# A change to a kernel

A Trainium2 kernel in raw Bass. Each change is traced through the code before it is run; then its result is given, and at the end why.

## The inputs

The reference program's inputs, by name, type and shape:

~~~text
x: float32 [16, 512, 256]
adj: int32 [16, 512, 512]
L0_gnn_Wq: float32 [256, 256]
L0_gnn_Wk: float32 [256, 256]
L0_gnn_Wv: float32 [256, 256]
L0_gnn_Wg: float32 [256, 512]
L0_gnn_bg: float32 [256]
L0_ffn_router_w: float32 [256, 8]
L0_ffn_Wg: float32 [8, 256, 512]
L0_ffn_Wu: float32 [8, 256, 512]
L0_ffn_Wd: float32 [8, 512, 256]
L0_ffn_Sg: float32 [256, 512]
L0_ffn_Su: float32 [256, 512]
L0_ffn_Sd: float32 [512, 256]
~~~

## The kernel

This version passes the check below. Parts that the changes do not touch are left out, as marked.

~~~python
from contextlib import ExitStack
import concourse.bass as bass
from concourse import mybir
P = 128
F32 = mybir.dt.float32
F32R = mybir.dt.float32r
BF16 = mybir.dt.bfloat16
I32 = mybir.dt.int32
U32 = mybir.dt.uint32
ALU = mybir.AluOpType
ACT = mybir.ActivationFunctionType
AX_X = mybir.AxisListType.X
# ... lines 13 to 16 left out
def attention_phase(nc, sems, x, adj, wqkv, wgate, bg, router_w, xn_dram, x1_dram, xs_dram, xg_dram,
                    ident, msum, region):
    NB, N, D = x.shape
    NT = N // P
# ... lines 21 to 25 left out
    E = router_w.shape[1]
# ... lines 27 to 31 left out
    with ctx:
# ... lines 33 to 36 left out
        banks = [ctx.enter_context(nc.psum_tensor(f"bank{i}", [P, 512], F32)) for i in range(8)]
# ... lines 38 to 41 left out
        G = banks[6:8]
# ... lines 43 to 50 left out
        gx = [sb(f"gx{s}", [P, NT, D]) for s in range(2)]
# ... lines 52 to 75 left out
        rw = sb("rw", [P, KF, E])
# ... lines 77 to 79 left out
        iota_i = sb("iota_i", [P, E], I32)
        iota_e = sb("iota_e", [P, E])
        tok_i = sb("tok_i", [P, NT], I32)
        onehot = sb("onehot", [P, 2 * NT, E], BF16)
        slot = sb("slot", [P, 2 * NT])
        start_e = sb("start_e", [P, E])
# ... lines 86 to 97 left out
        lg = sb("lg", [P, NT, E])
        mx8 = sb("mx8", [P, NT, 8])
        ix8 = sb("ix8", [P, NT, 8], U32)
        ef = sb("ef", [P, NT, 2])
        mb = sb("mb", [P, NT, E], BF16)
        msd = sb("msd", [P, E])
        posb = sb("posb", [P, NT, E])
        pick = sb("pick", [P, NT, 2, E])
        idx = sb("idx", [P, NT, 2], U32)
        dl = sb("dl", [P, NT])
        el = sb("el", [P, NT])
# ... lines 109 to 122 left out
        g_free = sem("g_free")
# ... lines 124 to 144 left out
        s_rt = sem("s_rt")
        s_el = sem("s_el")
# ... lines 147 to 150 left out
        s_held_pe, s_held_dve, s_held_pool, s_held_sp = (sem(f"s_held_{e}") for e in ("pe", "dve", "pool", "sp"))
        RT_MAX = NT
        RT_IX = RT_MAX + NT
        RT_EF = RT_IX + 1
        RT_OH = RT_EF + 1
        RT_MB = RT_OH + 1
        RT_DL = RT_MB + 1
        RT_MSD = RT_DL + 1
# ... lines 159 to 162 left out
        RT_PICK = RT_MS + 1
        RT_SLOT = RT_PICK + 1
        RT_IDX = RT_SLOT + 1
        RT = RT_IDX
        block = ctx.enter_context(nc.Block())
        x_t = x.rearrange("b (i p) d -> b p i d", p=P)
        adj_t = adj.rearrange("b (i p) n -> b p i n", p=P)
# ... lines 170 to 182 stand in the diff
            return G[(par * NU + ORDER.index(name)) % 2]
        def hi_index(b, name):
            return (b + 1) * len(HI) + HI.index(name)
        def iterations(eng, body):
            body(-1, 0, False, True, False)
            body(0, 1, True, True, False)
            body(1, 0, True, True, True)
            body(2, 1, True, True, True)
            with eng.Fori(1, (NB - 2) // 2) as i:
                body(i * 2 + 1, 0, True, True, True)
                body(i * 2 + 2, 1, True, True, True)
            body(NB - 1, 0, True, False, True)
            body(NB, 1, False, False, True)
        def ahead(b, h, att, pre):
            return (b, h + AHEAD, att) if h + AHEAD < NH else (b + 1, h + AHEAD - NH, pre)
        def behind(b, p, lag, att):
            if p >= lag:
                return b, p - lag, att
            before = att if not isinstance(b, int) else 0 < b <= NB
# ... lines 202 to 205 left out
        def _(sp):
# ... lines 207 to 212 left out
            sp.dma_start(bgt[:, :], bg.rearrange("(o d) -> o d", o=1).to_broadcast([P, D])).then_inc(s_w, 16)
            def body(b, par, att, pre, post):
                B = b + 1
                A = b - 1
                if pre:
                    if not isinstance(B, int) or B > 0:
                        sp.wait_ge(g_full, unit(b - 1, "P1") + 1)
# ... lines 220 to 225 left out
                if post:
# ... lines 227 to 233 left out
                for h in range(NH):
                    if h == 2 and pre:
# ... lines 236 to 238 left out
                                     xn[:, :, :]).then_inc(s_xnst, 16)
                    if h == 3 and pre:
                        sp.wait_ge(s_bias, B * 2 + 1)
                        sp.dma_start(adj_i[:, :, :], (adj_t[B] if isinstance(B, int) else
                                     adj_t[bass.ds(B, 1)].rearrange("o p i n -> p (o i) n"))[:, 2:4]).then_inc(s_adj, 16)
                    gb, gh, there = ahead(b, h, att, pre)
                    if there:
# ... lines 246 to 252 stand in the diff
                            sp.wait_ge(t_full, b * POS + r * NT + NT)
                            sp.nop().then_inc(s_held_sp, 1)
                        m, j = r // HPT, r % HPT
                        sp.wait_ge(g_free, unit(b, "K0" if m == 0 else "K1") + 1)
                        for rows, (a, c) in enumerate([(QH, KH), (QL, KH), (QH, KL)]):
                            sp.dma_start(f32(stack[DK * rows:DK * rows + DK, r, :, :]),
                                         f32(qk[DK * j:DK * j + DK, m, a:c + 1:c - a, :])).then_inc(s_ref[r], 16)
                    if h == 6 and post:
# ... lines 261 to 268 left out
            sp.wait_ge(s_st, NB * 32)
        @block.tensor
        def _(pe):
# ... lines 272 to 281 left out
            def do_unit(b, par, name):
                B, A = b + 1, b - 1
                o = bank(par, name)
                k = int(name[1])
                s = par
                if not (isinstance(b, int) and b == -1 and ORDER.index(name) == 0):
                    pe.wait_ge(g_free, unit(b, name) - 1)
# ... lines 289 to 291 left out
                elif name[0] in "QK":
                    pe.wait_ge(g_free, unit(b, "P1") + 1)
# ... lines 294 to 297 left out
                elif name[0] in "VG":
# ... lines 299 to 305 left out
                elif name[0] == "M":
# ... lines 307 to 313 left out
                elif name[0] == "C":
                    pe.wait_ge(s_norm, A * 6 + 6)
                    last = turn(o, c_tok, k)
                elif name[0] == "Z":
                    pe.wait_ge(g_free, unit(b, "C1") + 1)
# ... lines 319 to 324 left out
                elif name[0] == "X":
                    pe.wait_ge(s_xn2, A * NT + NT)
                    last = turn(o, xn2, k)
                elif name[0] == "L":
                    pe.wait_ge(g_free, unit(b, "X1") + 1)
                    zt = z[:, :, :].rearrange("p i d -> p (i d)")
                    for kf in range(KF):
                        last = pe.matmul(o[0:E, :], rw[:, kf, :], zt[:, N * kf:N * kf + N],
                                         start=kf == 0, stop=kf == KF - 1)
                elif name[0] == "T":
                    pe.wait_ge(g_free, unit(b, "L0") + 1)
                    pe.nop().then_inc(s_held_pe, 1)
                    lgt = diff[:, :, :].rearrange("p i d -> p (i d)")
# ... lines 338 to 344 stand in the diff
                            pe.matmul(o[:, E * i:E * i + E], ones_b[:, :], mb[:, j, :], start=False, stop=False)
                        last = pe.matmul(o[:, E * i:E * i + E], ones_b[:, :], msum[:, :], start=False, stop=True)
                last.then_inc(g_full, 1)
            def body(b, par, att, pre, post):
                here = 1 - par
                for h in range(NH):
                    for t in range(NT):
                        p = h * NT + t
                        if att:
# ... lines 354 to 356 left out
                            if p == 0:
                                pe.wait_ge(g_free, unit(b - 1, "M1") + 1)
# ... lines 359 to 365 left out
                        gb, gh, there = ahead(b, h, att, pre)
                        if there:
                            g5 = (gb * NH + gh) * (NT + 1)
                            first = isinstance(gb, int) and gb == 0 and gh == 0
                            for i in {0: [0, 1], 1: [2, 3]}.get(t, []):
# ... lines 371 to 374 left out
                                pe.matmul(S[(gh * (NT + 1) + i) % 2][:, :], stack[0:SR, gh, 0, P * i:P * i + P],
                                          stack[0:SR, gh, 1, :], start=True, stop=True).then_inc(s_full, 1)
                            if t == NT - 1:
                                pe.wait_ge(s_mcol, (gb * NH + gh) * 2 + 2)
                                pe.wait_ge(s_done, g5 + NT - 1)
                                pe.transpose(S[(gh * (NT + 1) + NT) % 2][0:2 * NT, 0:P],
                                             mcol[:, gh % 2, :, :].rearrange("p t i -> p (t i)"),
# ... lines 382 to 388 stand in the diff
                                pe.nop().then_inc(g_full, 1)
                        eb, ep, was = behind(b, p, LAG, att)
                        if was:
                            eh, et = ep // NT, ep % NT
                            vs = v[here if ep <= p else par]
                            if ep == 0:
                                pe.wait_ge(g_free, unit(eb - 1, "V1") + 1)
# ... lines 396 to 402 left out
                        eb, ep, was = behind(b, p, 2 * NT, att)
                        if was and t == 0:
                            eh = ep // NT
                            pe.wait_ge(s_ct, eb * NH + eh + 1)
                            pe.wait_ge(b_free, eb * NH + eh)
                            for i in range(NT):
                                last = pe.transpose(BT[:, VW * i:VW * i + 2 * DK + 1],
                                                    ct[eh % 2][0:2 * DK + 1, P * i:P * i + P],
# ... lines 411 to 416 stand in the diff
            zf = z[:, :, :].rearrange("p i d -> p (i d)")
            df = diff[:, :, :].rearrange("p i d -> p (i d)")
            act.activation(wqkv_h[:, 0, :], zf[:, 0:3 * D], ACT.Copy).then_inc(s_set, 1)
            act.activation(wqkv_h[:, 1, :], df[:, 0:3 * D], ACT.Copy).then_inc(s_set, 1)
            act.activation(wg_h[:, :, :], x1[:, :, :], ACT.Copy).then_inc(s_set, 1)
            def evacuate(b, par, name):
                B, A = b + 1, b - 1
                o = bank(par, name)
                k = int(name[1])
                act.wait_ge(g_full, unit(b, name) + 1)
                if name[0] in "MXLT":
                    act.wait_ge(g_free, unit(b, name))
                if name[0] == "P":
                    act.activation(xt_h[:, k, :], o[:, :], ACT.Copy).then_inc(g_hi, 1)
                elif name[0] in "QK":
                    if name == "Q0":
# ... lines 433 to 435 left out
                elif name[0] == "V":
                    if att_before(b):
                        act.wait_ge(pv, b * POS)
                    act.activation(v[par][:, 2 * k:2 * k + 2, :, 0:DK].rearrange("p i h d -> p (i h) d"),
                                   o[:, :].rearrange("p (j d) -> p j d", d=DK), ACT.Copy).then_inc(g_hi, 1)
                elif name[0] == "M":
                    if att_before(b):
                        act.wait_ge(t_full, b * POS)
                    act.activation(bias_t[par][:, 2 * k:2 * k + 2, :], o[:, :].bitcast(BF16).rearrange(
                        "p (i n) -> p i n", n=N), ACT.Copy).then_inc(g_free, 1)
                elif name[0] == "C":
                    act.activation(ct_h[:, k, :], o[:, :], ACT.Copy).then_inc(g_hi, 1)
                elif name[0] == "X":
                    act.wait_ge(s_mix, A * 2 + 1)
                    act.activation(zf[:, N * k:N * k + N], o[:, :], ACT.Copy).then_inc(g_free, 1)
                elif name[0] == "L":
                    act.wait_ge(s_mix, A * 2 + 2)
                    act.activation(df[0:E, 0:N], o[0:E, :], ACT.Copy).then_inc(g_free, 1)
                elif name[0] == "T":
# ... lines 455 to 460 stand in the diff
                A = b - 1
                for h in range(NH):
                    for t in range(NT):
                        p = h * NT + t
                        if p - 1 in UNITS:
# ... lines 466 to 472 stand in the diff
                                if name in HI:
                                    act.wait_ge(g_hi, hi_index(b, name))
                                else:
                                    act.wait_ge(g_free, unit(b, name))
                                act.nop().then_inc(g_hi if name in HI else g_free, 1)
                        if att:
                            n = b * POS + p
# ... lines 480 to 482 left out
                            act.activation(pf[p % 4][:, :], T[p % 2][:, :], ACT.Exp, scale=SCALE).then_inc(p_exp, 1)
                        eb, ep, was = behind(b, p, 1, att)
                        if was and ep % 2 == 1:
                            n = eb * POS + ep
                            act.wait_ge(p_exp, n + 1)
                            act.wait_ge(p_hi, n)
                            if not isinstance(eb, int) or eb > 0 or ep >= 4:
                                act.wait_ge(pv, n - 3)
                            act.activation(ph[ep % 4][:, :], pf[ep % 4][:, :], ACT.Copy).then_inc(p_hi, 1)
# ... lines 492 to 500 stand in the diff
                            act.wait_ge(pv, eb * POS + eh * NT + NT)
                            if not (isinstance(eb, int) and eb == 0 and eh < 2):
                                act.wait_ge(b_full, eb * NH + eh - 1)
                            act.activation(ct[eh % 2][0:2 * DK + 1, :], C[0:2 * DK + 1, :], ACT.Copy).then_inc(s_ct, 1)
                        eb, ep, was = behind(b, p, 2 * NT + 1, att)
                        if was and t == 1:
                            eh = ep // NT
                            act.wait_ge(b_full, eb * NH + eh + 1)
                            if eh % 4 == 0:
                                act.wait_ge(s_norm, eb * 6)
                            act.activation(cb[:, eh, :, 0:2 * DK + 1],
# ... lines 512 to 517 stand in the diff
            df = diff[:, :, :].rearrange("p i d -> p (i d)")
            dve.memset(f32(stack[SR:SR + 2, :, 1, :]), 1.0).then_inc(s_set, 1)
            for s in range(2):
                for i in range(NT):
                    dve.memset(f32(v[s][:, i, :, 2 * DK:2 * DK + 2]), 1.0).then_inc(s_set, 1)
            dve.memset(msum[:, :], 0.0).then_inc(s_rt0, 1)
            dve.wait_ge(s_const, 9)
            dve.tensor_scalar(xn2[:, :, WT], tok_i[:, :], -float(N), None, ALU.add).then_inc(s_rt0, 1)
            dve.tensor_copy(iota_e[:, :], iota_i[:, :]).then_inc(s_rt0, 1)
            dve.wait_ge(s_rt0, 3)
            dve.tensor_scalar(start_e[:, :], iota_e[:, :], float(region), None, ALU.mult).then_inc(s_rt0, 1)
            dve.wait_ge(s_set, 12)
            dve.tensor_tensor(wqkv_l[:, 0, :], zf[:, 0:3 * D], f32(wqkv_h[:, 0, :]), ALU.subtract).then_inc(s_lo, 1)
            dve.tensor_tensor(wqkv_l[:, 1, :], df[:, 0:3 * D], f32(wqkv_h[:, 1, :]), ALU.subtract).then_inc(s_lo, 1)
            dve.tensor_tensor(wg_l[:, :, :], x1[:, :, :], f32(wg_h[:, :, :]), ALU.subtract).then_inc(s_lo, 1)
            dve.wait_ge(s_lo, 3)
            dve.wait_ge(s_rt0, 4)
            dve.nop().then_inc(s_set, 2)
            def low(b, par, name):
                B, A = b + 1, b - 1
                o = bank(par, name)
                k = int(name[1])
                if name[0] in "PQKVC":
                    dve.wait_ge(g_hi, hi_index(b, name) + 1)
                else:
                    dve.wait_ge(g_full, unit(b, name) + 1)
                dve.wait_ge(g_free, unit(b, name))
                if name[0] == "P":
                    dve.tensor_tensor(xt_l[:, k, :], o[:, :], f32(xt_h[:, k, :]), ALU.subtract).then_inc(g_free, 1)
                elif name[0] in "QK":
                    hi, lo = (QH, QL) if name[0] == "Q" else (KH, KL)
                    dve.tensor_tensor(qk[:, k, lo, :], o[:, :], f32(qk[:, k, hi, :]), ALU.subtract).then_inc(g_free, 1)
                elif name[0] == "V":
                    vv = v[par][:, 2 * k:2 * k + 2, :, :]
                    dve.tensor_tensor(vv[:, :, :, DK:2 * DK].rearrange("p i h d -> p (i h) d"),
                                      o[:, :].rearrange("p (j d) -> p j d", d=DK),
                                      f32(vv[:, :, :, 0:DK].rearrange("p i h d -> p (i h) d")),
                                      ALU.subtract).then_inc(g_free, 1)
# ... lines 556 to 562 stand in the diff
                    dve.wait_ge(s_rt, A * RT)
                    dve.tensor_tensor(z[:, 2 * k:2 * k + 2, :], o[:, :].rearrange("p (i d) -> p i d", d=D),
                                      gx[par][:, 2 * k:2 * k + 2, :], ALU.add).then_inc(g_free, 1)
                elif name[0] == "R":
                    dve.tensor_tensor(posb[:, :, :], o[:, 0:NT * E].rearrange("p (i e) -> p i e", e=E),
                                      start_e[:, :].rearrange("p (o e) -> p o e", o=1).to_broadcast([P, NT, E]),
                                      ALU.add).then_inc(g_free, 1)
            def skip(b, name):
                if name in HI:
                    dve.wait_ge(g_hi, hi_index(b, name) + 1)
                else:
                    dve.wait_ge(g_full, unit(b, name) + 1)
                dve.wait_ge(g_free, unit(b, name))
                dve.nop().then_inc(g_free, 1)
# ... lines 577 to 580 left out
            def variance(st, m, va, s, base):
                dve.wait_ge(s, base + NT)
                dve.nop().then_inc(s_held_dve, 1)
# ... lines 584 to 586 left out
                dve.tensor_scalar(va[:, :], m[:, :, 1], LN_EPS, None, ALU.add).then_inc(s, 1)
            def normalise(half, b):
                hs = slice(4 * half, 4 * half + 4)
                base = b * 6 + 3 * half
                dve.wait_ge(b_free, b * NH + 4 * half + 4)
                dve.wait_ge(s_norm, base)
                dve.reciprocal(rden[:, hs, :], cb[:, hs, :, 2 * DK]).then_inc(s_norm, 1)
                cv = c_tok[:, :, :].rearrange("p i (h d) -> p h i d", d=DK)[:, hs]
                dve.tensor_tensor(cv, cb[:, hs, :, 0:DK], cb[:, hs, :, DK:2 * DK], ALU.add).then_inc(s_norm, 1)
# ... lines 596 to 603 stand in the diff
                dve.wait_ge(s_scat, A * 16 * 2 * NT)
                dve.tensor_scalar(ea[:, :], el[:, :], 1.0, None, ALU.add).then_inc(s_rt, 1)
                dve.wait_ge(s_rt, rt + RT_EA)
                dve.reciprocal(wv[:, :, 0], ea[:, :]).then_inc(s_rt, 1)
                dve.wait_ge(s_rt, rt + RT_W0)
# ... lines 609 to 614 stand in the diff
                dve.wait_ge(g_free, unit(b, "R0") + 1)
                oh = onehot[:, :, :].rearrange("p (i k) e -> p i k e", k=2)
                dve.tensor_tensor(pick[:, :, :, :], oh, posb[:, :, :].rearrange("p i (o e) -> p i o e", o=1)
                                  .to_broadcast([P, NT, 2, E]), ALU.mult).then_inc(s_rt, 1)
                dve.wait_ge(s_rt, rt + RT_PICK)
                sv = slot[:, :]
                dve.tensor_reduce(sv, pick[:, :, :, :].rearrange("p i k e -> p (i k) e"), AX_X,
                                  ALU.add).then_inc(s_rt, 1)
                dve.wait_ge(s_rt, rt + RT_SLOT)
                dve.tensor_copy(idx[:, :, :].rearrange("p i k -> p (i k)"), sv).then_inc(s_rt, 1)
            def body(b, par, att, pre, post):
                B, A = b + 1, b - 1
# ... lines 627 to 644 stand in the diff
                            dve.wait_ge(p_exp, n + 1)
                            dve.wait_ge(p_hi, n)
                            if not isinstance(eb, int) or eb > 0 or ep >= 4:
                                dve.wait_ge(pv, n - 3)
                            dve.tensor_copy(ph[ep % 4][:, :], pf[ep % 4][:, :]).then_inc(p_hi, 1)
                        gb, gh, there = ahead(b, h, att, pre)
                        if there:
                            gg = gb * NH + gh
                            slot2 = gh % 2
                            bq = bias_q[par if gh < AHEAD and h + AHEAD >= NH else 1 - par]
                            for i in {0: [0, 1], 1: [2, 3]}.get(t, []):
# ... lines 656 to 661 left out
                                dve.nop().then_inc(s_held_dve, 1)
                                dve.tensor_tensor_reduce(o[:, :], o[:, :], bq[:, i, :], 1.0, 3.0 * MASKED,
                                                         ALU.add, ALU.max, mx[:, slot2, i:i + 1]).then_inc(s_done, 1)
                            if t == 2:
# ... lines 666 to 672 left out
                                dve.scalar_tensor_tensor(out=mc[:, 1, :], in0=mx[:, slot2, :], scalar=-1.0,
                                                         in1=mc[:, 0, :], op0=ALU.mult,
                                                         op1=ALU.subtract).then_inc(s_mcol, 1)
                            if t == 3:
                                dve.wait_ge(s_full, gg * (NT + 1) + NT + 1)
                                if not (isinstance(gb, int) and gb == 0 and gh < 4):
                                    fb = gb if gh >= 4 else gb - 1
# ... lines 680 to 692 stand in the diff
                                                  ALU.subtract, ALU.mult).then_inc(s_xn, 1)
                        if p == 6 and ((0 < b <= NB) if isinstance(b, int) else True):
                            normalise(1, A)
                        if p == 24 and att:
                            if post:
                                dve.wait_ge(s_d, A * 2 + 2)
                                dve.wait_ge(g_full, unit(b, "C1") + 1)
                            normalise(0, b)
                        if pre and p in (11, 14):
# ... lines 702 to 705 left out
                            dve.tensor_scalar(bias_q[par][:, 2 * k:2 * k + 2, :], adj_i[:, :, :], 0.0, MASKED,
                                              ALU.is_equal, ALU.mult).then_inc(s_bias, 1)
                        if post and p == 17:
                            dve.wait_ge(s_z, A + 1)
                            dve.wait_ge(s_d, A * 2 + 2)
                            dve.scalar_tensor_tensor(out=df[:, :], in0=zf[:, :], scalar=1.0, in1=df[:, :],
                                                     op0=ALU.add, op1=ALU.mult).then_inc(s_mix, 1)
                        if post and p == 18:
                            dve.wait_ge(s_mix, A * 2 + 1)
                            x1f = x1[:, :, :].rearrange("p i d -> p (i d)")
                            dve.scalar_tensor_tensor(out=x1f, in0=df[:, :], scalar=0.5, in1=x1f,
                                                     op0=ALU.mult, op1=ALU.add).then_inc(s_mix, 1)
                        if post and p == 19:
                            dve.wait_ge(s_mix, A * 2 + 2)
                            statistics(x1, stats2, s_stat2, A * (2 * NT + 1))
                        if post and p == 20:
                            dve.wait_ge(s_xn2, A * NT)
                            variance(stats2, mv2, vr2, s_stat2, A * (2 * NT + 1))
                        if post and p == 22:
                            dve.wait_ge(s_rstd2, A + 1)
                            dve.wait_ge(s_scat, A * 16 * 2 * NT)
                            dve.wait_ge(s_st, A * 32)
# ... lines 728 to 763 stand in the diff
                pool.memset(m[:, :], 0.0).then_inc(s_const, 1)
            pool.memset(below[:, :], 1.0).then_inc(s_const, 1)
            pool.memset(ones_b[:, :], 1.0).then_inc(s_const, 1)
            pool.memset(mhalf[:, :], -0.5).then_inc(s_half, 1)
            pool.wait_ge(s_const, 4)
            for m in (ident, ident_b):
                pool.affine_select(out=m[:, :], in_=m[:, :], compare_op=ALU.not_equal, fill=1.0, base=0,
# ... lines 771 to 773 left out
            pool.iota(iota_i[:, :], [[1, E]], base=0, channel_multiplier=0).then_inc(s_const, 1)
            pool.iota(tok_i[:, :], [[P, NT]], base=0, channel_multiplier=1).then_inc(s_const, 1)
            pool.wait_ge(s_half, 1)
            def scatter(A, j):
                if j == 0:
                    pool.wait_ge(s_rt, A * RT + RT_IDX)
                    pool.nop().then_inc(s_held_pool, 1)
                i, k = j // 2, j % 2
                pool.indirect_dma_start(
                    out=xg_dram, out_offset=bass.IndirectOffsetOnAxis(ap=idx[:, i, k:k + 1], axis=0),
                    in_=xn2[:, i, :], in_offset=None).then_inc(s_scat, 16)
            def body(b, par, att, pre, post):
                B, A = b + 1, b - 1
# ... lines 787 to 793 stand in the diff
                    if post and p in (13, 15):
                        pool.wait_ge(s_norm, A * 6 + 6)
                        pool.wait_ge(s_xp, A * 32 + 32)
                        if p == 13:
                            pool.wait_ge(g_free, (b) * NU)
                            pool.tensor_tensor(diff[:, :, :], xnp[:, :, :], c_tok[:, :, :], ALU.subtract).then_inc(s_d, 1)
                        else:
                            pool.wait_ge(s_st, A * 32)
                            pool.wait_ge(s_xn2, A * NT)
                            pool.tensor_tensor(x1[:, :, :], xp[:, :, :], c_tok[:, :, :], ALU.add).then_inc(s_d, 1)
                    if post and p == 21:
                        pool.wait_ge(s_stat2, A * (2 * NT + 1) + 2 * NT + 1)
                        pool.tensor_tensor(rstd2[:, :], vr2[:, :], mhalf[:, :], ALU.pow).then_inc(s_rstd2, 1)
                    if att:
# ... lines 808 to 811 left out
                        pool.tensor_tensor(pl[p % 4][:, :], pf[p % 4][:, :], f32(ph[p % 4][:, :]),
                                           ALU.subtract).then_inc(p_lo, 1)
            iterations(pool, body)
            for j in range(2 * NT):
                scatter(NB - 1, j)
            pool.wait_ge(s_scat, NB * 2 * NT * 16)
def ffn_phase(nc, sems, w_dram, xs_dram, x1_dram, xg_dram, out, ident, msum, nb, region, experts, inter):
    D = out.shape[1]
# ... lines 820 to 822 left out
    NT = BLOCK // P
# ... lines 824 to 835 left out
    with ctx:
# ... lines 837 to 840 left out
        banks = [ctx.enter_context(nc.psum_tensor(f"fbank{i}", [P, 512], F32)) for i in range(8)]
# ... lines 842 to 866 left out
        ef = sb("eft", [P, experts])
# ... lines 868 to 913 left out
        s_held_dve, s_held_pool, s_held_sp = (sem(f"f_held_{e}") for e in ("dve", "pool", "sp"))
# ... lines 915 to 937 left out
        def _(pool):
            pool.memset(fones[:, :], 1.0).then_inc(s_k, 1)
            pool.memset(pad[:, :, :], 0.0).then_inc(s_k, 1)
            def low(s, part, before):
                pool.wait_ge(s_wh, before + part + 1)
                c = slice(CH * part, CH * part + CH)
                pool.tensor_tensor(wl[s][:, c], raw[s][:, c], f32(wh[s][:, c]), ALU.subtract).then_inc(s_wl, 1)
            for part in range(3):
                low(SW, part, 0)
# ... lines 947 to 957 left out
            def add(n, s, first):
# ... lines 959 to 966 left out
                pool.nop().then_inc(s_held_pool, 1)
                for i in range(NT):
                    pool.indirect_dma_start(
                        out=out, out_offset=bass.IndirectOffsetOnAxis(ap=ix[s][:, i:i + 1], axis=0),
                        in_=yb[s][:, i, :], in_offset=None, compute_op=ALU.add).then_inc(s_acc, 16)
            def body(n, s, shared, before, after):
                if after is False:
                    for part in range(3):
                        low(1 - s, part, parts(n + 1, False))
                if before is False:
                    add(n - 1, 1 - s, isinstance(n, int) and n == SH + 1)
            blocks(pool, body)
            add(NBLK - 1, (NBLK - 1) % 2, False)
            pool.wait_ge(s_acc, NR * NT * 16)
        @block.sync
        def _(sp):
# ... lines 983 to 1008 left out
            def body(n, s, shared, before, after):
# ... lines 1010 to 1019 left out
                if after is not None:
                    sp.wait_ge(x_full, (n - 1) * KF + KF)
                    sp.nop().then_inc(s_held_sp, 1)
                    if after:
                        load_shared(n + 1, 1 - s)
                    else:
# ... lines 1026 to 1028 left out
                        if not before:
                            sp.wait_ge(s_tk, (n - SH) * TK)
                            sp.nop().then_inc(s_held_sp, 1)
# ... lines 1032 to 1147 left out
        def _(dve):
# ... lines 1149 to 1153 left out
            def over(a, shape, pattern):
                return a.rearrange(pattern, o=1).to_broadcast(shape)
# ... lines 1156 to 1166 left out
            def low_x(n, s):
                for k in range(KF):
                    dve.wait_ge(x_hi, n * 2 + k + 1)
                    dve.tensor_tensor(xl[s][:, k, :], TB[k][:, :], f32(xh[s][:, k, :]), ALU.subtract).then_inc(x_lo, 1)
            def mul(n, s, m):
# ... lines 1172 to 1178 left out
                dve.tensor_tensor(al[s][:, m, :], am[m % 2][:, :], f32(ah[s][:, m, :]), ALU.subtract).then_inc(s_al, 1)
            def out_shared(n, s):
# ... lines 1181 to 1183 left out
                for j in range(2):
                    dve.wait_ge(y_full, n * 2 + j + 1)
                    dve.tensor_tensor(yb[s][:, 2 * j:2 * j + 2, :], OB[j][:, :].rearrange("p (i d) -> p i d", d=D),
                                      x1b[s][:, 2 * j:2 * j + 2, :], ALU.add).then_inc(s_y[j], 1)
            def take(n, s):
# ... lines 1189 to 1195 left out
                dve.nop().then_inc(s_held_dve, 1)
# ... lines 1197 to 1200 left out
                dve.scalar_tensor_tensor(out=wa[:, :], in0=xb[s][:, :, WE], scalar=own[:, 0:1], in1=xb[s][:, :, W0],
                                         op0=ALU.is_equal, op1=ALU.mult).then_inc(s_tk, 1)
# ... lines 1203 to 1205 left out
                dve.tensor_tensor(wt[s][:, :], wa[:, :], wb[:, :], ALU.add).then_inc(s_tk, 1)
            def tables():
                dve.wait_ge(s_k, 7)
                dve.tensor_copy(kf_[:, :], ki[:, :]).then_inc(s_k, 1)
                dve.tensor_copy(ef[:, :], ei[:, :]).then_inc(s_k, 1)
# ... lines 1211 to 1215 left out
                dve.tensor_scalar(est[:, :], ef[:, :], float(region), None, ALU.mult).then_inc(s_k, 1)
# ... lines 1217 to 1222 left out
                chain(dve.tensor_reduce(nblk[:, :], cmp[:, :, :], AX_X, ALU.add))
                chain(dve.tensor_tensor_scan(cum[:, :], ones_e[:, :], nblk[:, :], 0.0, ALU.mult, ALU.add))
                chain(dve.tensor_tensor(base[:, :], cum[:, :], nblk[:, :], ALU.subtract))
                chain(dve.scalar_tensor_tensor(out=shift[:, :], in0=base[:, :], scalar=float(BLOCK), in1=est[:, :],
                                               op0=ALU.mult, op1=ALU.subtract))
# ... lines 1228 to 1233 left out
                chain(dve.tensor_tensor(ge0[:, :, :], ge0[:, :, :], ge1[:, :, :], ALU.subtract))
                chain(dve.tensor_tensor(rows[:, :, :], over(jr[:, :], [P, NR, experts], "p (j o) -> p j o"),
                                        over(shift[:, :], [P, NR, experts], "p (o e) -> p o e"), ALU.subtract))
                dve.tensor_tensor(tstart[:, :], cnt[:, :], est[:, :], ALU.add).then_inc(s_k, 1)
                dve.tensor_scalar(trf[:, :], ge1[:, :, experts - 1], float(UNUSED), None, ALU.mult).then_inc(s_k, 1)
                chain(dve.tensor_tensor(rows[:, :, :], rows[:, :, :], ge0[:, :, :], ALU.mult))
                dve.tensor_tensor(ge1[:, :, :], ge0[:, :, :], over(ef[:, :], [P, NR, experts], "p (o e) -> p o e"),
                                  ALU.mult).then_inc(s_k, 1)
                dve.wait_ge(s_k, 19)
                dve.tensor_tensor(tofff[:, :, :], tofff[:, :, :],
                                  over(tstart[:, :], [P, experts, NT], "p (e o) -> p e o"), ALU.add).then_inc(s_k, 1)
                dve.tensor_reduce(tef[:, :], ge1[:, :, :], AX_X, ALU.add).then_inc(s_k, 1)
                chain(dve.tensor_reduce(jr[:, :], rows[:, :, :], AX_X, ALU.add))
                dve.wait_ge(s_k, 21)
                chain(dve.tensor_tensor(trf[:, :], trf[:, :], jr[:, :], ALU.add))
# ... lines 1249 to 1281 left out
def program(nc, x, adj, wqkv, wgate, bg, router_w, w_all, out):
# ... lines 1283 to 1288 left out
    xn_dram = nc.dram_tensor("xn_dram", (tokens, d), F32, kind="Internal").ap()
    x1_dram = nc.dram_tensor("x1_dram", (tokens, d), F32, kind="Internal").ap()
    xs_dram = nc.dram_tensor("xs_dram", (tokens, d), F32, kind="Internal").ap()
    xg_dram = nc.dram_tensor("xg_dram", (experts * region + BLOCK, XW), F32, kind="Internal").ap()
# ... lines 1293 to 1300 left out
def kernel(x, adj, L0_gnn_Wq, L0_gnn_Wk, L0_gnn_Wv, L0_gnn_Wg, L0_gnn_bg, L0_ffn_router_w,
# ... lines 1302 to 1321 left out
    for name, a in arrays.items():
        a = np.ascontiguousarray(a)
        in_map[f"in_{name}"] = a
        args.append(nc.dram_tensor(f"in_{name}", a.shape, mybir.dt.from_np(a.dtype), kind="ExternalInput").ap())
    nb, n, d = arrays["x"].shape
    out = nc.dram_tensor("out_x", (nb * n + BLOCK, d), F32, kind="ExternalOutput").ap()
# ... lines 1328 to 1330 left out
~~~

## The check

Each version is built for the chip and then run in the instruction-level simulator with its race detector on. The run must end, and the outputs must be finite and agree with the reference within bounds. A version can fail by a data race, a semaphore race, a deadlock, NaN or inf, wrong values, a read of memory that it has not written, or a refusal by the build. The simulator fills memory that was never written with NaN and refuses most reads of bytes that still belong to an earlier tile. The race detector takes semaphore waits and drains, with what follows from them, as order. Queue order serves between TensorE's matmuls and transposes, except in the row-tile case below; on another engine it does not order a compute instruction's write after an earlier compute instruction's read, whatever the distance. It also counts as data races, when nothing orders them, two engines on one PSUM bank and 32-partition quadrant, reads included; two matmuls from different row tiles of one tiling mode into one bank and quadrant; and two Pool instructions in which different Q7 cores both read or both write the same 16 partitions, the cores being counted from each operand's start partition. A wait on an engine's compute instruction covers its earlier compute instructions. Most reads of SBUF or PSUM bytes last written under another tensor's name are refused, padding included.

## Change 1, to the kernel above

~~~diff
--- before.py
+++ after.py
@@ -170,13 +170,17 @@
         xn_t = xn_dram.rearrange("(b i p) d -> b p i d", p=P, i=NT)
         x1_t = x1_dram.rearrange("(b i p) d -> b p i d", p=P, i=NT)
         xs_t = xs_dram.rearrange("(b i p) d -> b p i d", p=P, i=NT)
-        UNITS = {6: "P0", 7: "P1", 8: "C0", 9: "C1", 10: "Q0", 11: "K0", 12: "Z0", 13: "Z1",
-                 14: "Q1", 15: "K1", 16: "V0", 17: "V1", 18: "G0", 19: "M0", 20: "M1", 21: "G1",
-                 23: "X0", 24: "X1", 26: "L0", 28: "T0", 31: "R0"}
+        UNITS = {2: "R0", 3: "G0", 5: "G1", 8: "C0", 9: "C1", 10: "P0", 11: "P1", 12: "Z0", 13: "Z1",
+                 14: "Q0", 15: "K0", 17: "V0", 18: "Q1", 20: "K1", 21: "V1", 22: "M0", 23: "M1",
+                 24: "X0", 25: "X1", 27: "L0", 29: "T0"}
         ORDER = list(UNITS.values())
         NU = len(ORDER)
         HI = [u for u in ORDER if u[0] in "PQKVC"]
-        POST = "CZXLTR"
+        def has(b, name, att, pre, post):
+            kind = name[0]
+            return late(b) if kind == "R" else att if kind == "G" else post if kind in "CZXLT" else pre
+        def late(b):
+            return b >= 2 if isinstance(b, int) else True
         def unit(b, name):
             return (b + 1) * NU + ORDER.index(name)
         def bank(par, name):
@@ -246,7 +250,7 @@
                         sp.wait_ge(s_done, (gb * NH + gh) * (NT + 1) + NT + 1)
                         sp.dma_start(f32(stack[SR:SR + 2, gh, 0, :]).rearrange("t (i c) -> t i c", c=P),
                                      f32(row[:, gh % 4, :])).then_inc(s_row[gh], 16)
-                    for r in {3: [0, 1], 4: [2, 3], 5: [4], 6: [5, 6], 7: [7]}.get(h, []):
+                    for r in {4: [0, 1], 5: [2, 3], 6: [4, 5], 7: [6, 7]}.get(h, []):
                         if not pre:
                             continue
                         if att:
@@ -338,7 +342,7 @@
                     for i in range(NT):
                         last = pe.transpose(o[:, E * i:E * i + E], lgt[0:E, P * i:P * i + P], ident[0:E, 0:E])
                 elif name[0] == "R":
-                    pe.wait_ge(s_rt, A * RT + RT_MB)
+                    pe.wait_ge(s_rt, (b - 2) * RT + RT_MB)
                     for i in range(NT):
                         pe.matmul(o[:, E * i:E * i + E], below[:, :], mb[:, i, :], start=True, stop=False)
                         for j in range(i):
@@ -382,7 +386,7 @@
                                              ident[:, :]).then_inc(s_full, 1)
                         if p in UNITS:
                             name = UNITS[p]
-                            if (post if name[0] in POST else pre):
+                            if has(b, name, att, pre, post):
                                 do_unit(b, par, name)
                             else:
                                 pe.wait_ge(g_full, unit(b, name))
@@ -411,6 +415,7 @@
                                                     ident[0:2 * DK + 1, 0:2 * DK + 1])
                             last.then_inc(b_full, 1)
             iterations(pe, body)
+            do_unit(NB + 1, NB % 2, "R0")
         @block.scalar
         def _(act):
             act.wait_ge(s_w, 80)
@@ -455,6 +460,9 @@
                     act.wait_ge(s_rt, A * RT)
                     act.activation(lg[:, :, :], o[:, 0:NT * E].rearrange("p (i e) -> p i e", e=E),
                                    ACT.Copy).then_inc(g_free, 1)
+            def second_choice(A):
+                act.wait_ge(s_rt, A * RT + RT_DL)
+                act.activation(el[:, :], dl[:, :], ACT.Exp).then_inc(s_el, 1)
             def att_before(b):
                 return not isinstance(b, int) or b >= 1
             def body(b, par, att, pre, post):
@@ -466,7 +474,7 @@
                             name = UNITS[p - 1]
                             if name[0] in "ZGR":
                                 pass
-                            elif post if name[0] in POST else pre:
+                            elif has(b, name, att, pre, post):
                                 evacuate(b, par, name)
                             else:
                                 act.wait_ge(g_full, unit(b, name) + 1)
@@ -492,9 +500,8 @@
                         if p == 16 and post:
                             act.wait_ge(g_free, unit(b, "Z1") + 1)
                             act.activation(z[:, :, :], z[:, :, :], ACT.Tanh, scale=0.5).then_inc(s_z, 1)
-                        if p == 31 and post:
-                            act.wait_ge(s_rt, A * RT + RT_DL)
-                            act.activation(el[:, :], dl[:, :], ACT.Exp).then_inc(s_el, 1)
+                        if p == 2 and late(b):
+                            second_choice(b - 2)
                         eb, ep, was = behind(b, p, NT + LAG - 1, att)
                         if was and t == (NT + LAG - 1) % NT:
                             eh = ep // NT
@@ -512,6 +519,7 @@
                                            BT[:, 0:NT * VW].rearrange("p (i w) -> p i w", w=VW)[:, :, 0:2 * DK + 1],
                                            ACT.Copy).then_inc(b_free, 1)
             iterations(act, body)
+            second_choice(NB - 1)
         @block.vector
         def _(dve):
             zf = z[:, :, :].rearrange("p i d -> p (i d)")
@@ -556,7 +564,7 @@
                 elif name[0] == "C":
                     dve.tensor_tensor(ct_l[:, k, :], o[:, :], f32(ct_h[:, k, :]), ALU.subtract).then_inc(g_free, 1)
                 elif name[0] == "G":
-                    dve.tensor_tensor(gx[par][:, 2 * k:2 * k + 2, :], o[:, :].rearrange("p (i d) -> p i d", d=D),
+                    dve.tensor_tensor(gx[1 - par][:, 2 * k:2 * k + 2, :], o[:, :].rearrange("p (i d) -> p i d", d=D),
                                       bgt[:, :].rearrange("p (o d) -> p o d", o=1).to_broadcast([P, 2, D]),
                                       ALU.add).then_inc(g_free, 1)
                 elif name[0] == "Z":
@@ -596,8 +604,35 @@
                 dve.wait_ge(s_norm, base + 2)
                 dve.tensor_tensor(cv, cv, rden[:, hs, :].rearrange("p h (i o) -> p h i o", o=1)
                                   .to_broadcast([P, 4, NT, DK]), ALU.mult).then_inc(s_norm, 1)
-            def finish_routing(b, par):
-                A = b - 1
+            def choose(b, A):
+                rt = A * RT
+                dve.wait_ge(g_free, unit(b, "T0") + 1)
+                dve.wait_ge(s_rt, rt)
+                dve.nop().then_inc(s_held_dve, 1)
+                for i in range(NT):
+                    dve.max(mx8[:, i, :], lg[:, i, :]).then_inc(s_rt, 1)
+                dve.wait_ge(s_rt, rt + RT_MAX)
+                dve.nop().then_inc(s_held_dve, 1)
+                for i in range(NT):
+                    dve.max_index(ix8[:, i, :], mx8[:, i, :], lg[:, i, :]).then_inc(s_rt, 1)
+                dve.wait_ge(s_rt, rt + RT_IX)
+                dve.tensor_copy(ef[:, :, :], ix8[:, :, 0:2]).then_inc(s_rt, 1)
+            def mark(A):
+                rt = A * RT
+                dve.wait_ge(s_rt, rt + RT_EF)
+                oh = onehot[:, :, :]
+                dve.tensor_tensor(oh, ef[:, :, :].rearrange("p i (k o) -> p (i k) o", o=1)
+                                  .to_broadcast([P, 2 * NT, E]),
+                                  iota_e[:, :].rearrange("p (o e) -> p o e", o=1)
+                                  .to_broadcast([P, 2 * NT, E]), ALU.is_equal).then_inc(s_rt, 1)
+                dve.wait_ge(s_rt, rt + RT_OH)
+                ohk = oh.rearrange("p (i k) e -> p i k e", k=2)
+                dve.tensor_tensor(mb[:, :, :], ohk[:, :, 0, :], ohk[:, :, 1, :], ALU.add).then_inc(s_rt, 1)
+                dve.tensor_tensor(dl[:, :], mx8[:, :, 1], mx8[:, :, 0], ALU.subtract).then_inc(s_rt, 1)
+                dve.wait_ge(s_rt, rt + RT_MB)
+                dve.tensor_reduce(msd[:, :], mb[:, :, :].rearrange("p i e -> p e i"), AX_X,
+                                  ALU.add).then_inc(s_rt, 1)
+            def weigh(A):
                 rt = A * RT
                 wv = xn2[:, :, W0:W1 + 1]
                 dve.wait_ge(s_el, A + 1)
@@ -609,6 +644,8 @@
                 dve.tensor_copy(xn2[:, :, WE], ef[:, :, 0]).then_inc(s_rt, 1)
                 dve.tensor_scalar(xn2[:, :, WT], xn2[:, :, WT], float(N), None, ALU.add).then_inc(s_rt, 1)
                 dve.tensor_tensor(wv[:, :, 1], el[:, :], wv[:, :, 0], ALU.mult).then_inc(s_rt, 1)
+            def place(b, par):
+                rt = (b - 2) * RT
                 dve.wait_ge(g_full, unit(b, "R0") + 1)
                 low(b, par, "R0")
                 dve.tensor_tensor(msum[:, :], msum[:, :], msd[:, :], ALU.add).then_inc(s_rt, 1)
@@ -627,18 +664,12 @@
                 for h in range(NH):
                     for t in range(NT):
                         p = h * NT + t
-                        if p == 0 and (not isinstance(b, int) or b >= 0):
-                            if not isinstance(b, int) or b >= 2:
-                                finish_routing(b - 1, 1 - par)
-                            else:
-                                skip(b - 1, "R0")
-                        if p - 2 in UNITS and UNITS[p - 2][0] not in "R":
+                        if p - 2 in UNITS:
                             name = UNITS[p - 2]
-                            if name[0] in "PQKVCGZ":
-                                if post if name[0] in POST else pre:
-                                    low(b, par, name)
-                                else:
-                                    skip(b, name)
+                            if name[0] in "PQKVCGZ" and has(b, name, att, pre, post):
+                                low(b, par, name)
+                            elif name[0] in "PQKVCGZ" or (name == "R0" and not late(b)):
+                                skip(b, name)
                         eb, ep, was = behind(b, p, 1, att)
                         if was and ep % 2 == 0:
                             n = eb * POS + ep
@@ -680,13 +711,13 @@
                                     dve.wait_ge(s_row[(gh - 4) % NH], fb * 16 + 16)
                                 dve.tensor_copy(row[:, gh % 4, :], S[(gh * (NT + 1) + NT) % 2][0:2 * NT, 0:P]
                                                 ).then_inc(s_done, 1)
-                        if pre and p == 2:
+                        if pre and p == 4:
                             dve.wait_ge(s_x, B * 16 + 16)
                             statistics(xn, stats, s_stat, B * (2 * NT + 1))
-                        if pre and p == 3:
+                        if pre and p == 5:
                             dve.wait_ge(s_xn, B * NT)
                             variance(stats, mv, vr, s_stat, B * (2 * NT + 1))
-                        if pre and p == 5:
+                        if pre and p == 7:
                             dve.wait_ge(s_rstd, B + 1)
                             for i in range(NT):
                                 dve.tensor_scalar(xn[:, i, :], xn[:, i, :], mv[:, i, 0:1], rstd[:, i:i + 1],
@@ -728,36 +759,18 @@
                             for i in range(NT):
                                 dve.tensor_scalar(xn2[:, i, 0:D], x1[:, i, :], mv2[:, i, 0:1], rstd2[:, i:i + 1],
                                                   ALU.subtract, ALU.mult).then_inc(s_xn2, 1)
-                        if post and p == 29:
-                            rt = A * RT
-                            dve.wait_ge(g_free, unit(b, "T0") + 1)
-                            dve.wait_ge(s_rt, rt)
-                            dve.nop().then_inc(s_held_dve, 1)
-                            for i in range(NT):
-                                dve.max(mx8[:, i, :], lg[:, i, :]).then_inc(s_rt, 1)
-                            dve.wait_ge(s_rt, rt + RT_MAX)
-                            dve.nop().then_inc(s_held_dve, 1)
-                            for i in range(NT):
-                                dve.max_index(ix8[:, i, :], mx8[:, i, :], lg[:, i, :]).then_inc(s_rt, 1)
-                            dve.wait_ge(s_rt, rt + RT_IX)
-                            dve.tensor_copy(ef[:, :, :], ix8[:, :, 0:2]).then_inc(s_rt, 1)
-                        if post and p == 30:
-                            rt = A * RT
-                            dve.wait_ge(s_rt, rt + RT_EF)
-                            oh = onehot[:, :, :]
-                            dve.tensor_tensor(oh, ef[:, :, :].rearrange("p i (k o) -> p (i k) o", o=1)
-                                              .to_broadcast([P, 2 * NT, E]),
-                                              iota_e[:, :].rearrange("p (o e) -> p o e", o=1)
-                                              .to_broadcast([P, 2 * NT, E]), ALU.is_equal).then_inc(s_rt, 1)
-                            dve.wait_ge(s_rt, rt + RT_OH)
-                            ohk = oh.rearrange("p (i k) e -> p i k e", k=2)
-                            dve.tensor_tensor(mb[:, :, :], ohk[:, :, 0, :], ohk[:, :, 1, :], ALU.add).then_inc(s_rt, 1)
-                            dve.tensor_tensor(dl[:, :], mx8[:, :, 1], mx8[:, :, 0], ALU.subtract).then_inc(s_rt, 1)
-                            dve.wait_ge(s_rt, rt + RT_MB)
-                            dve.tensor_reduce(msd[:, :], mb[:, :, :].rearrange("p i e -> p e i"), AX_X,
-                                              ALU.add).then_inc(s_rt, 1)
+                        if post and p == 31:
+                            choose(b, A)
+                        if late(b) and p == 0:
+                            mark(b - 2)
+                        if late(b) and p == 2:
+                            weigh(b - 2)
+                        if late(b) and p == 3:
+                            place(b, par)
             iterations(dve, body)
-            finish_routing(NB, (NB + 1) % 2)
+            mark(NB - 1)
+            weigh(NB - 1)
+            place(NB + 1, NB % 2)
         @block.gpsimd
         def _(pool):
             for m in (ident, ident_b):
@@ -787,7 +800,7 @@
                 for p in range(POS):
                     if (b >= 2 if isinstance(b, int) else True) and 5 <= p < 5 + 2 * NT:
                         scatter(b - 2, p - 5)
-                    if pre and p == 4:
+                    if pre and p == 6:
                         pool.wait_ge(s_stat, B * (2 * NT + 1) + 2 * NT + 1)
                         pool.wait_ge(s_xn, B * NT)
                         pool.tensor_tensor(rstd[:, :], vr[:, :], mhalf[:, :], ALU.pow).then_inc(s_rstd, 1)
~~~

### Trace

1. Hunks in order.
   - `UNITS` is reordered; `has` and `late` replace `POST` (banks `G`, `g_full`, `g_free`, `g_hi`).
   - SP refreshes of `stack` move to heads 4 to 7 (`s_ref`).
   - PE "R" now waits on routing b-2, and a tail `do_unit(NB + 1, ...)` is added.
   - ACT `second_choice` moves from p 31 to p 2, with a tail call.
   - "G" writes `gx[1 - par]`.
   - `finish_routing` and the p 29/30 blocks become `choose`, `mark`, `weigh` and `place`.
   - DVE skip logic changes. Statistics, variance and normalisation move to p 4, 5, 7; Pool `rstd` moves to p 6.

2. Unit count. The new dictionary holds R0 G0 G1 C0 C1 P0 P1 Z0 Z1 Q0 K0 V0 Q1 K1 V1 M0 M1 X0 X1 L0 T0. That is 21, the old number and odd, so `(par * NU + index) % 2` still alternates across bodies: T0 in par 1 gives 41 % 2 = 1, and the next R0 in par 0 gives 0. The tail R0 has par `NB % 2` = 0 after `body(NB, 1, ...)`. Its unit is (NB+2)*21, exactly the count after bodies -1..NB.

3. Does every unit raise `g_full` and `g_free` once? In body -1, R0, G and C lack `has`. PE takes the skip, ACT passes R and G, and DVE skips G and C. R0 is skipped by `(name == "R0" and not late(b))` at p 4, before G0 at p 5. In body 2 `late` holds: `place` at p 3 frees R0 through `low`, and at p 4 neither branch fires. Body 1 skips. Body NB skips G since att is False. Each is freed once and in order. For C in body -1, ACT raises `g_hi` and DVE raises `g_free`.

4. Is G given the right x? G in body b at p 3 and 5 reads the `xt` that P0/P1 wrote in body b-1. PE waits `g_free >= unit(b, name) - 1`, which at G0 is all of body b-1. The next overwrite is ACT's P0 at p 11, after `g_full` of P0, which covers the earlier G1 matmuls because the Trainium skill (TensorE page) has matmuls complete in program order. DVE's `xt_l` write follows through `g_hi`.

5. Does `gx` match? G in body 0 (par 1) writes `gx[0]`; Z in body 1 (par 0) reads `gx[0]`, batch 0 in both. The overwrite in body 2 (par 1) again hits `gx[0]`. Its `dve.wait_ge(g_free, unit(b, name))` includes Z1's increment of body 1, so the earlier DVE read is ordered by a semaphore. Correct.

6. Routing counts. With NT = 4: MAX 4, IX 8, EF 9, OH 10, MB 11, DL 12, MSD 13. `choose(b, b-1)` at p 31 of body 1 makes 0..9 for A = 0; `mark(0)` at p 0 of body 2 makes 10..13; `weigh(0)` and `place(2)` make the rest. The order of increments equals the old one. At the end `choose` in body NB does A = NB-1, and the tail functions finish that same A.

7. Can the old buffers be overwritten early? `mark(A)` writes `mb` after `place(A-1)` waited `g_full` of its R0. It writes `dl` after `weigh(A-1)` waited `s_el`. ACT writes `el` after `s_rt >= A*RT + 12`, beyond all reads of A-1. `weigh` waits `s_scat >= A*128`, so `xn2` columns and later `idx` are free of A-1's DMAs. `choose` waits `s_rt >= A*RT` before touching `mx8`, `ix8`, `ef`; ACT's T waits the same before writing `lg`. PE reads `msum` for A after `s_rt >= A*RT + 11`, behind the addition for A-1. All ordered.

8. Does the early routing form a cycle? DVE p 0 `mark` needs only `choose`. ACT p 2 waits on it. DVE p 2 `weigh` waits on ACT p 2, after DVE's own work of p 2, so PE p 3 still gets `s_mcol`. PE p 2 needs count 11. DVE p 3 `place` needs PE p 2, and its row copy precedes it. PE G1 at p 5 needs R0 free, given at DVE p 3. `LAG` is not printed. A moderate lag closes the `pv` waits here, as the four `ph` slots imply.

9. Pool. `scatter(b-2, 0)` at p 5 now precedes `rstd` at p 6. It needs RT_IDX from DVE p 3; DVE's wait for `s_rstd` is at p 7, and variance at p 5 lies between. No cycle. P0 at p 10 follows the normalisation at p 7.

10. `diff`. Pool at p 13 waits `g_free >= b*NU`, which covers only through body b-2. Could T0 of body b-1 still read `diff`? Pool also waits `s_norm >= A*6 + 6`, raised by DVE at p 6 of body b, after `choose` in body b-1 waited for T0's `g_free`. Closed by that chain.

11. Middle units. C1 at 9 is freed at DVE 11; Z0 at 12 waits for it. Z1 at 13 is freed at DVE 15 before tanh at ACT 16. V1 at 21 is freed at DVE 23; ACT's M0 at p 23 waits for that, and DVE p 23 needs ACT only through p 22. X0 at 24 follows `xn2` of p 22, then L0, T0, and `choose` at p 31.

12. Stack refresh. K0 is freed at DVE 17 and K1 at DVE 22. Refreshes of heads 0, 1 come in SP h 4, and heads 4, 5 in h 6. SP h 4 first waits for the row of head 4+AHEAD, made at DVE p 19. With AHEAD 2 or 3, next-batch head 0 is scored at p 24 or 20, after this. With AHEAD 4 it would be scored at p 16, and SP would wait for a row depending on its own later refresh. AHEAD's value is left out, so this hang is possible but not shown. Head 7 keeps its place and its `t_full` wait; later heads only gain slack before their next-body use.

13. Legality. The split functions contain the same operations on the same engines, `b - 2` stays an affine loop value, and `late` returns True for a loop variable. No new memory name is created.

14. Forecast. The printed lines show no open race or count error. The riskiest new access is the overwrite of `gx[1 - par]`, closed by `dve.wait_ge(g_free, unit(b, name))`. The residual doubt is a hang through the unseen AHEAD or lines of the "VG" branch. A pass is expected.

Verdict before the run: it passes the check (chance of passing: 82 in 100).

### Result

The version passed the check.

## Why change 1 passed

A near version deadlocked:

~~~text
DeadlockException: Deadlock detected!
simulate(): machine quiescent with 7 timeline(s) still parked — deadlock:
  Core 0: ACT waits for PE, PE waits for ACT.
  The program has branches, so an instruction said to be still to come may never run.
  Core 0: ACT is stuck at I-4744 (Activation, kernel.py:435): g_full (Sem111) is 5 and must be >= 6. PE I-788 (Matmult, kernel.py:284) would add 1, but comes 4 instructions after I-784, where PE is stuck; 163 more instructions would add to it.
[cut]
~~~

From that version to this one:

~~~diff
--- before.py
+++ after.py
@@ -665,5 +665,5 @@
                     for t in range(NT):
                         p = h * NT + t
-                        if p - 2 in UNITS and UNITS[p - 2][0] not in "R":
+                        if p - 2 in UNITS:
                             name = UNITS[p - 2]
                             if name[0] in "PQKVCGZ" and has(b, name, att, pre, post):
~~~

The place most easily broken is body -1, where `R0` is now unit 0 and has no routing to finish. PE counts it with `pe.nop().then_inc(g_full, 1)`, ACT does `pass` for `"ZGR"`, so only DVE can raise `g_free` for it. The passing line `if p - 2 in UNITS:` lets the branch `(name == "R0" and not late(b))` call `skip` at p 4. G0's skip at p 5 needs that count.

The near version's `UNITS[p - 2][0] not in "R"` makes that branch unreachable. `g_free` stays 0 and DVE likely parks in G0's `dve.wait_ge(g_free, unit(b, name))`, which needs 1. PE skips R0, G0, G1, C0 and C1, so `g_full` is 5. At P0, PE likely waits in `pe.wait_ge(g_free, unit(b, name) - 1)` for 4. ACT waits for `g_full` 6, which is P0's `unit` 5 plus 1: the message's values. The message names only ACT and PE; the DVE link comes from the code, the rest being cut.

Before the change, `skip(b - 1, "R0")` at p 0 gave the count. The rule, from the code: each unit, done or skipped, must raise `g_free` once, in order. From body 2 on, `late(b)` holds and `low` raises it.

On a chip. No chip run of this version is shown, and a pass in the simulator leaves that open.

The trace in hindsight. Step 3 decided it: it names the `R0` branch at p 4 ahead of G0 at p 5, the very count the near version loses.

Step 12 has a false statement: "later heads only gain slack before their next-body use". The refreshes of heads 2 and 3 move from h 4 to 5, of head 4 from 5 to 6 and of head 6 from 6 to 7, so they lose slack; heads 5 and 7 keep their place. Its open hang for AHEAD 4 is settled for this version by the run, which ended. Step 8's "moderate lag" rests on the unprinted `LAG` and is a guess; the run met no such hang.

To carry over. When a unit in a counted sequence moves to a new place and is skipped in the first bodies, check for each counter that the unit must raise that the skip branch on the engine that raises it is reachable and raises it once, before the next unit waits on it.
